# A change to a kernel

A Trainium2 kernel in raw Bass. Each change is traced through the code before it is run; then its result is given, and at the end why.

## The inputs

From the reference program:

~~~python
kernel_name = 'mk_prb_d1_jaxref_r8_1df775'
_drawn_inputs = setup_inputs
def setup_inputs(seed: int=0):
    np.random.seed(seed)
    _w = jnp.asarray
    def _L0_attn_setup():
        import jax, jax.numpy as jnp
        import numpy as np
        B, T, D, H = (4, 256, 128, 16)
        HD = D // H
        EPS = 1e-05
        NEG = 10000000000.0
        key = jax.random.key(seed)
        k1, k2, k3 = jax.random.split(key, 3)
        return {'target': jax.random.normal(k1, (B, T, D), dtype=jnp.float32), 'w_qkv': jax.random.normal(k2, (D, 3 * D), dtype=jnp.float32) * 0.02, 'w_proj': jax.random.normal(k3, (D, D), dtype=jnp.float32) * (0.02 / np.sqrt(24.0)), 'b_proj': jnp.zeros((D,), dtype=jnp.float32), 'ln_gamma': jnp.ones((D,), dtype=jnp.float32), 'ln_beta': jnp.zeros((D,), dtype=jnp.float32)}
    _L0_attn_in = _L0_attn_setup()
    def _L0_ffn_setup():
        import jax, jax.numpy as jnp
        import numpy as np
        E, D, MULT, K = (8, 128, 4, 2)
        B, S = (4, 256)
        H = MULT * D
        key = jax.random.key(seed)
        k0, k1, k2, k3 = jax.random.split(key, 4)
        x = jax.random.normal(k0, (B, S, D), dtype=jnp.float32)
        Wr = jax.random.normal(k1, (E, D), dtype=jnp.float32) * D ** (-0.5)
        W1 = jax.random.normal(k2, (E, D, H), dtype=jnp.float32) * D ** (-0.5)
        b1 = jnp.zeros((E, H), dtype=jnp.float32)
        W2 = jax.random.normal(k3, (E, H, D), dtype=jnp.float32) * H ** (-0.5)
        b2 = jnp.zeros((E, D), dtype=jnp.float32)
        return {'x': x, 'Wr': Wr, 'W1': W1, 'b1': b1, 'W2': W2, 'b2': b2}
    _L0_ffn_in = _L0_ffn_setup()
    _d = {'L0_attn_target': _L0_attn_in['target'], 'L0_attn_w_qkv': _L0_attn_in['w_qkv'], 'L0_attn_w_proj': _L0_attn_in['w_proj'], 'L0_attn_b_proj': _L0_attn_in['b_proj'], 'L0_attn_ln_gamma': _L0_attn_in['ln_gamma'], 'L0_attn_ln_beta': _L0_attn_in['ln_beta'], 'L0_ffn_Wr': _L0_ffn_in['Wr'], 'L0_ffn_W1': _L0_ffn_in['W1'], 'L0_ffn_b1': _L0_ffn_in['b1'], 'L0_ffn_W2': _L0_ffn_in['W2'], 'L0_ffn_b2': _L0_ffn_in['b2']}
    _x0 = _d['L0_attn_target']
    _d['L0_attn_target'] = jax.random.normal(jax.random.fold_in(jax.random.key(seed), 1), (32, 256, 128), dtype=_x0.dtype)
    del _x0
    return _d
def setup_inputs(seed=0):
    import zlib
    import numpy as np
    out = dict(_drawn_inputs(seed))
    spreads = {'L0_attn_b_proj': (0.0, 0.1),
     'L0_attn_ln_gamma': (1.0, 0.2),
     'L0_attn_ln_beta': (0.0, 0.1),
     'L0_ffn_b1': (0.0, 0.544),
     'L0_ffn_b2': (0.0, 0.371)}
    factors = {'L0_attn_w_qkv': 8.0, 'L0_attn_w_proj': 8.0}
    for name, (base, spread) in spreads.items():
        noise = np.random.default_rng([zlib.crc32(name.encode()), seed]).standard_normal(out[name].shape)
        drawn = base * np.exp(spread * noise) if base else spread * noise
        out[name] = jnp.asarray(drawn.astype(out[name].dtype))
    for name, factor in factors.items():
        out[name] = (out[name] * factor).astype(out[name].dtype)
    return out
~~~

## The kernel

This version passes the check below. Parts that the changes do not touch are left out, as marked.

~~~python
from contextlib import ExitStack
import concourse.bass as bass
from concourse import mybir
F32 = mybir.dt.float32
F16 = mybir.dt.float16
BF16 = mybir.dt.bfloat16
I32 = mybir.dt.int32
U32 = mybir.dt.uint32
ALU = mybir.AluOpType
ACT = mybir.ActivationFunctionType
AX = mybir.AxisListType
P = 128
def attention_and_moe(nc, x, w_qkv, w_proj, b_proj, gamma, beta, w_router, w1, b1, w2, b2, out):
    B, T, D = x.shape
    E, _, HID = w1.shape
    H = 16
    HD = D // H
    QT = T // P
    NT = B * QT
    HC = HID // P
    G, J = 4, 4
    ROWS = P // J
    SHIFT_ROW = 3
    LN_EPS = 1e-5
# ... lines 25 to 27 left out
    S = 2 * P
    NS = B * T * 2 // S + E
    SW = D + 5
    NOWHERE = float(1 << 29)
    CHUNKS = 4
    TC = NT // CHUNKS
    assert D == P and QT == 2 and HD == 8 and G * J == H and ROWS == 4 * HD
    ctx = ExitStack()
    with ctx:
        def sb(name, shape, dt=F32):
            return ctx.enter_context(nc.sbuf_tensor(name, shape, dt))
        def sem(name):
            return ctx.enter_context(nc.semaphore(name))
        qk_rows = nc.dram_tensor("qk_rows", [2, 2, P, 4, T], F16).ap()
        parts_dram = nc.dram_tensor("parts_dram", [2 * B * T + NS * S, D], F32).ap()
        x_slots = nc.dram_tensor("x_slots", [NS * S, SW], F32).ap()
# ... lines 44 to 57 stand in the diff
        beta_bc = sb("beta_bc", [P, D])
        head_edge = sb("head_edge", [P, H])
        is_edge = sb("is_edge", [P, 1])
        stats = sb("stats", [P, NT, 6])
        mean = sb("mean", [P, NT])
        var = sb("var", [P, NT])
# ... lines 64 to 72 stand in the diff
        v_aug = sb("v_aug", [P, 2, QT, H, 32])
        shift = sb("shift", [P, QT, J, G])
        shift_T = sb("shift_T", [H, T], F16)
# ... lines 76 to 84 left out
        rstd2 = sb("rstd2", [P, QT])
        y2 = sb("y2", [P, QT, D])
        PIECES = E
        piece = (pieces_f32[:, 0, :], pieces_f32[:, 1, :])
        others, place, rank, prob = (probs[:, u, 0:NT * E].rearrange("p (t e) -> p t e", e=E) for u in range(4))
        is_top16, key16 = (probs[:, 4, NT * E // 2 * u:NT * E // 2 * (u + 1)].bitcast(BF16).rearrange("p (t e) -> p t e", e=E) for u in range(2))
        pick16 = probs[:, 5, 0:NT * E].bitcast(BF16).rearrange("p (c t e) -> p c t e", c=2, e=E)
        top = sb("top", [P, 2, NT])
# ... lines 93 to 112 left out
        packed_i = sb("packed_i", [P, 2, RUNS], I32)
        slot = sb("slot", [P, 2, NT])
# ... lines 115 to 121 stand in the diff
        b2_twice = sb("b2_twice", [2, E, D])
        b2_high, b2_parts = (split[:, 4 * u:4 * u + 4, :].rearrange("p r q -> p (r q)").rearrange("p (e d) -> p e d", e=E)
# ... lines 124 to 137 left out
        wide = [ctx.enter_context(nc.psum_tensor(f"wide{i}", [P, 1024], F32)) for i in range(2)]
        logits = wide[0][:, 0:NT * E].rearrange("p (t e) -> p t e", e=E)
        bank = {n: ctx.enter_context(nc.psum_tensor(f"bank_{n}", [P, 512], F32)) for n in ("maxA", "maxB", "head", "misc")}
        x_loaded = [sem(f"x_loaded{c}") for c in range(2 * CHUNKS)]
        weights_loaded = sem("weights_loaded")
        consts = sem("consts")
        prep = sem("prep")
        var_ready = sem("var_ready")
        rstd_ready = sem("rstd_ready")
        moments_ready = sem("moments_ready")
# ... lines 148 to 160 stand in the diff
        qk_hi_ready = sem("qk_hi_ready")
        qk_high_ready = sem("qk_high_ready")
# ... lines 163 to 167 left out
        xpb_ready = sem("xpb_ready")
        st2_ready = sem("st2_ready")
# ... lines 170 to 175 stand in the diff
        fill_ready = sem("fill_ready")
        slots_filled = sem("slots_filled")
        less_top = sem("less_top")
        exp_router = sem("exp_router")
# ... lines 180 to 202 left out
        PROJECT, MAXIMA, SOFT, FINISH, LAST = range(5)
        SEND = SOFT
        STAGES = 5
        USES = [
# ... lines 207 to 209 left out
            ("maxB", "m5", MAXIMA), ("wide1", "s1", SOFT), ("misc", "oT0", FINISH),
            ("maxA", "m6", MAXIMA), ("maxB", "m7", MAXIMA), ("wide0", "s2", SOFT),
            ("misc", "oT1", FINISH), ("maxA", "m8", MAXIMA), ("maxB", "m9", MAXIMA),
            ("head", "onT", FINISH), ("wide1", "s3", SOFT), ("maxA", "m10", MAXIMA),
# ... lines 214 to 220 stand in the diff
        def has(s, stage):
            return 0 <= s - stage < B if isinstance(s, int) else True
        def use(s, what):
            name = next(n for n, w, _ in USES if w == what)
            mine = [(w, h) for n, w, h in USES if n == name]
# ... lines 226 to 237 left out
        def full(eng, s, what):
            name, before = use(s, what)
            eng.wait_ge(filled[name], before + 1)
            return buf(name), emptied[name]
# ... lines 242 to 244 left out
        def later(eng, sem_, count, when):
            if when:
                eng.wait_ge(sem_, count)
        def beyond(s, n):
            return s > n if isinstance(s, int) else True
        def steps(eng, step, after=((), ()), first_tile=None, written_out=False):
# ... lines 251 to 257 stand in the diff
            if count:
                with eng.Fori(0, count // 2) as i:
                    for k in range(2):
                        step(i * 2 + (first_whole + k), k)
            for s in range(first_whole + count, B + STAGES - 1):
                if s == B + 2 and first_tile:
                    experts = first_tile()
                step(s, s % 2)
            return experts
# ... lines 267 to 270 left out
        def tiles(eng, step, load=True, experts=None, begun=0):
# ... lines 272 to 288 left out
        def sends(s, what):
# ... lines 290 to 292 left out
            else:
                places = ("m0", "s1", "s3") if (s - TAIL) % 2 == 0 else SEND_AFTER
                begin = 2 * (TAIL - SEND) + (5 * (s - TAIL) + 1) // 2
            return [t for u, t in enumerate(range(begin, begin + len(places))) if places[u] == what and 0 <= t < NT]
        def part_of(i, low):
            w, at = 2 * (2 * i // PIECES) + low, 2 * HID * (i % (PIECES // 2))
            return w_parts[:, w, at:at + 2 * HID]
# ... lines 300 to 309 stand in the diff
            else:
                eng.wait_ge(normed_dve, g - ACT_GROUPS + 1)
        block = ctx.enter_context(nc.Block())
        @block.sync
        def _(sp):
            xt = x.rearrange("b (t p) d -> p (b t) d", p=P)
# ... lines 316 to 336 stand in the diff
                kr = qk_rows[par, 1, :, :, :].rearrange("(g jd) t q -> (jd t) g q", g=G)
                for j in range(J):
                    rows = slice(ROWS * j, ROWS * (j + 1))
                    sp.dma_start(q_diag[rows, par, gs, j, :], qr[j, :, gs, :]).then_inc(half_loaded[h], 16)
                sp.dma_start(k_cat[:, par, gs, :], kr[:, gs, :]).then_inc(half_loaded[h], 16)
            def step(s, par):
# ... lines 343 to 346 left out
                if has(s, MAXIMA):
                    b = s - MAXIMA
                    if has(s - 1, SOFT):
                        name, before = use(s - 1, "s5")
                        sp.wait_ge(filled[name], before + 1)
# ... lines 352 to 357 stand in the diff
                    sp.wait_ge(qk_high_ready, s + 1)
                    sp.nop(nofuse=True)
                    sp.dma_start(qk_rows[par, :, :, :, :].rearrange("c p t q -> p c (t q)"),
# ... lines 361 to 367 left out
                if has(s, MAXIMA):
                    b = s - MAXIMA
                    made(sp, s, "shift")
                    sp.nop(nofuse=True)
# ... lines 372 to 377 stand in the diff
            sp.wait_ge(packing, EXPERTS_PACKED)
            def tile(s, k, experts):
                quad = k % 4
                if not first(s):
                    return
                later(sp, xg_used, s * 2 - 6, beyond(s, 3))
                sp.nop(nofuse=True)
                sp.dma_start(xg[:, quad, :, :], x_slots[bass.ds(s * S, S), :].rearrange("(t p) d -> p t d", p=P)).then_inc(xg_loaded[quad], 16)
# ... lines 386 to 389 left out
            for c in range(LAST_CHUNKS):
                if c >= PART_BUFS:
                    sp.wait_ge(out_ready, c - PART_BUFS + 1)
                sp.dma_start(parts[:, c % PART_BUFS, :, :], both[:, LC * c:LC * (c + 1), :]).then_inc(parts_loaded[c % PART_BUFS], 16)
# ... lines 394 to 400 stand in the diff
            pool.memset(ident16[:, :], 0.0).then_inc(consts, 1)
            pool.memset(mask16[:, :], 0.0).then_inc(consts, 1)
            pool.memset(half[:, :], -0.5).then_inc(consts, 1)
            pool.memset(ones[:, :], 1.0).then_inc(consts, 1)
# ... lines 405 to 422 left out
            pool.iota(xn_rows[:, :, D + 1], pattern=[[2 * P, NT]], base=0, channel_multiplier=2,
                      allow_small_or_imprecise_dtypes=True).then_inc(consts, 1)
            pool.memset(xn_rows[:, :, D + 3], 1.0).then_inc(consts, 1)
            pool.iota(minus_row[:, :], pattern=[[0, 1]], base=0, channel_multiplier=-1,
# ... lines 427 to 448 stand in the diff
                                            in_=xn_rows[:, t, :], in_offset=None).then_inc(sent[t % 2], 16)
            def mask(s, u):
# ... lines 451 to 462 left out
            def step(s, par):
                if isinstance(s, int) and s == SEND:
                    pool.wait_ge(slots_filled, 256)
                    pool.wait_ge(route, ROUTE_DONE)
                for _, what, stage_ in USES:
                    if what[0] == "s" and what != "shift" and has(s, SOFT):
                        mask(s, int(what[1:]))
                    for t in sends(s, what):
# ... lines 471 to 481 stand in the diff
            def tile(s, k, experts):
                if second(s):
                    of = (k - 2) % DEST_BUFS
                    pool.wait_ge(y_ready, s * 2 - 2)
                    pool.nop(nofuse=True)
                    for t in range(2):
                        pool.indirect_dma_start(out=parts_dram, out_offset=bass.IndirectOffsetOnAxis(ap=dest[:, of, t:t + 1].bitcast(U32), axis=0),
                                                in_=y[:, of % Y_BUFS, t, :], in_offset=None).then_inc(placed[of], 16)
            tiles(pool, tile, load=False)
        @block.scalar
        def _(act):
            act.dma_start(wqkv[:, :], w_qkv).then_inc(weights_loaded, 16)
            act.dma_start(wp[:, :], w_proj).then_inc(weights_loaded, 16)
            act.dma_start(wr[:, :], w_router).then_inc(weights_loaded, 16)
# ... lines 496 to 530 stand in the diff
                        pass
                    elif what == "qk":
                        ps, _ = full(act, s, what)
# ... lines 534 to 539 left out
                    elif what in ("o0", "o1"):
                        ps, empty = full(act, s, what)
                        half_ = int(what[1:])
                        act.activation(o_T[:, 2 * half_:2 * half_ + 2, :], ps[:, :], ACT.Copy).then_inc(empty, 1)
                    elif what == "onT":
                        copy(s, what, o_nT[:, :], T)
                    elif what == "shift":
# ... lines 547 to 554 stand in the diff
            def hidden(s, par, e, half_):
                act.wait_ge(h_filled, s * 2 + (half_ + 1))
                for c in range(HC // 2 * half_, HC // 2 * (half_ + 1)):
                    act.activation(hT[:, par, c, :], wide[par][:, S * c:S * (c + 1)], ACT.Gelu,
                                   bias=b1_all[:, bass.ds(e, 1), c:c + 1].rearrange("p a b -> p (a b)")).then_inc(h_ready, 1)
# ... lines 560 to 563 left out
            def tile(s, k, experts):
# ... lines 565 to 574 left out
                if second(s):
# ... lines 576 to 580 left out
                    for t in range(2):
                        act.activation(y[:, of % Y_BUFS, t, :], bank[("head", "maxB")[par]][:, D * t:D * (t + 1)], ACT.Copy,
                                       scale=chosen[:, of, t, 0:1]).then_inc(y_ready, 1)
            def first_tile():
                act.wait_ge(expert_weights, 32)
                act.wait_ge(packing, EXPERTS_PACKED)
# ... lines 587 to 592 stand in the diff
                act.wait_ge(out_ready, c + 1)
                act.dma_start(out.rearrange("b (t p) d -> p (b t) d", p=P)[:, LC * c:LC * (c + 1), :],
                              x_all[:, LC * c:LC * (c + 1), :]).then_inc(out_stored, 16)
            act.wait_ge(out_stored, 16 * LAST_CHUNKS)
        @block.vector
        def _(dve):
            V = nc.vector
            dve.wait_ge(consts, 23)
            V.tensor_reduce(is_edge[:, :], head_edge[:, :], axis=AX.X, op=ALU.max).then_inc(prep, 1)
            dve.wait_ge(prep, 1)
            V.tensor_scalar(split[:, 7, :], split[:, 7, :], is_edge[:, :], SHIFT_UNIT, ALU.add, ALU.mult).then_inc(prep, 1)
            def normalise_group(g):
# ... lines 605 to 642 stand in the diff
                route_count += 1
                ins.then_inc(route, 1)
# ... lines 645 to 649 left out
            def picks():
                nonlocal route_count
                then(V.tensor_copy(order16[:, :], order[:, :]))
                dve.wait_ge(logits_filled, 1)
                for c in range(2):
                    of = (logits, others)[c]
                    then(V.tensor_reduce(top[:, c, :], of[:, :, :], axis=AX.X, op=ALU.max))
                    then(V.tensor_tensor(is_top16[:, :, :], of[:, :, :], over_experts(top[:, c, :]), ALU.is_equal))
                    then(V.tensor_tensor(key16[:, :, :], is_top16[:, :, :], over_tiles(order16[:, :], NT), ALU.mult))
                    then(V.tensor_reduce(best[:, c, :], key16[:, :, :], axis=AX.X, op=ALU.max))
                    then(V.tensor_tensor(pick16[:, c, :, :], over_tiles(order16[:, :], NT), over_experts(best[:, c, :]), ALU.is_equal))
                    if c == 0:
                        then(V.scalar_tensor_tensor(out=others[:, :, :].rearrange("p t e -> p (t e)"),
                                                    in0=pick16[:, 0, :, :].rearrange("p t e -> p (t e)"), scalar=-FAR,
                                                    in1=wide[0][:, 0:NT * E], op0=ALU.mult, op1=ALU.add))
                assert route_count == ROUTE_PICKED + 1, route_count
# ... lines 666 to 739 left out
            def low_parts(s):
                ps, empty = full(dve, s, "qk")
                dve.wait_ge(qk_hi_ready, s + 1)
                V.tensor_tensor(split[:, 2:6:3, :], ps[:, :].rearrange("p (c q) -> p c q", c=2),
                                split[:, 0:5:4, :], ALU.subtract).then_inc(empty, 1)
                V.tensor_copy(split[:, 1:7:5, :], split[:, 0:5:4, :]).then_inc(qk_high_ready, 1)
            def add_and_measure(s):
                b = s - FINISH
                ps, empty = full(dve, s, "proj")
                dve.wait_ge(xpb_ready, b * 1 + 1)
                V.tensor_tensor(x2[:, :, :], ps[:, 0:QT * D].rearrange("p (t d) -> p t d", t=QT), xpb[:, :, :], ALU.add).then_inc(empty, 1)
                made(dve, s, "proj")
                for t in range(QT):
                    V.bn_stats(st2[:, t, :], x2[:, t, :]).then_inc(st2_ready, 1)
                dve.wait_ge(st2_ready, b * 2 + 2)
                dve.nop(nofuse=True)
                for t in range(QT):
                    V.bn_aggr(mv2[:, t, :], st2[:, t, :]).then_inc(mv2_ready, 1)
                dve.wait_ge(mv2_ready, b * 3 + 2)
# ... lines 759 to 774 stand in the diff
                        pass
                    elif what[0] == "m":
                        maximum(s, int(what[1:]))
                    elif what == "qk":
                        low_parts(s)
                    elif what[:2] == "oT":
                        normalise(s, int(what[2:]))
                        if what == "oT1" and isinstance(s, int) and s == B + 1:
                            split_b2()
                    elif what == "proj":
                        for i in pieces(s - 1) if isinstance(s, int) else ():
                            low_piece(i)
                        add_and_measure(s)
                    if what == LAST_AFTER and has(s, LAST):
                        last(s)
                if isinstance(s, int) and s == FINISH:
                    pack_experts()
# ... lines 792 to 812 left out
            def tile(s, k, experts):
                quad = k % 4
                par = quad % 2
                if first(s):
                    dve.wait_ge(xg_loaded[quad], (s - quad) * 4 + 16)
                    V.scalar_tensor_tensor(out=chosen[:, k, :, :], in0=xg[:, quad, :, D + 4:D + 5].to_broadcast([P, 2, 2]),
                                           scalar=padded_experts[:, bass.ds(s + 2, 1)], in1=xg[:, quad, :, D + 2:D + 4],
                                           op0=ALU.not_equal, op1=ALU.mult).then_inc(choosing, 1)
                    dve.wait_ge(choosing, s + 1)
                    V.tensor_tensor(chosen[:, k, :, :], chosen[:, k, :, :], xg[:, quad, :, D:D + 2], ALU.add).then_inc(xg_used, 1)
                    dve.wait_ge(xg_T_high, s + 1)
                    V.tensor_tensor(xgT[:, par, 1, :], bank[("maxA", "misc")[par]][:, 0:S], xgT[:, par, 0, :], ALU.subtract).then_inc(xg_T_ready, 1)
                    later(dve, placed[k], (s - k) * 4, beyond(s, DEST_BUFS - 1))
                    dve.wait_ge(xg_used, s * 2 + 1)
                    V.tensor_tensor(dest[:, k, :], chosen[:, k, :, 1], spare_row[:, bass.ds(s * 2, 2)], ALU.min).then_inc(xg_used, 1)
# ... lines 828 to 835 stand in the diff
                dve.wait_ge(parts_loaded[c % PART_BUFS], 16 * (c // PART_BUFS + 1))
                V.tensor_tensor(mine[:, :, 0:D], mine[:, :, 0:D], mine[:, :, D:2 * D], ALU.add).then_inc(parts_added, 1)
                dve.wait_ge(parts_added, c + 1)
                V.tensor_tensor(here, here, mine[:, :, 0:D], ALU.add).then_inc(out_ready, 1)
        @block.tensor
        def _(pe):
            M = nc.tensor.matmul
# ... lines 843 to 866 stand in the diff
                    for c in range(2):
                        last = M(wide[1][:, 512 * n_:512 * (n_ + 1)], counting[:, :], pick16[:, c, :, :].rearrange("p t e -> p (t e)"),
                                 start=(c == 0), stop=(c == 1))
                last.then_inc(route_counts, 1)
            def step(s, par):
# ... lines 872 to 896 left out
                def values(half_, of, count):
# ... lines 898 to 900 left out
                    for n_ in range(2):
                        g = 2 * half_ + n_
                        for kt in range(QT):
                            for j in range(J):
# ... lines 905 to 909 left out
                                last = M(dst, v_aug[:, of, kt, J * g + j, :], p_, start=(kt == 0), stop=(kt == 1),
                                         skip_group_check=True)
                    last.then_inc(fill_, 1)
# ... lines 913 to 925 stand in the diff
                    if t == 0:
                        made(pe, s, "o1")
                    for g in range(G):
                        last = nc.tensor.transpose(ps[:, P * g:P * (g + 1)], o_T[:, g, P * t:P * (t + 1)], ident[:, :])
# ... lines 930 to 950 left out
                for _, what, stage_ in USES:
# ... lines 952 to 970 left out
                    else:
                        {"qk": project_qk, "v": project_v, "shift": transpose_shifts,
                         "onT": transpose_normed, "proj": project_out}[what]()
# ... lines 974 to 980 stand in the diff
                e_2, e_1 = expert_of(experts, k, 2), expert_of(experts, k, 0)
                if first(s):
                    pe.wait_ge(xg_loaded[quad], (s - quad) * 4 + 16)
                    later(pe, xg_T_ready, s - 1, beyond(s, 1))
                    for t in range(2):
                        last = nc.tensor.transpose(bank[("maxA", "misc")[par]][:, P * t:P * (t + 1)], xg[:, quad, t, 0:D], ident[:, :])
# ... lines 987 to 1010 left out
            def first_tile():
# ... lines 1012 to 1014 left out
                pe.wait_ge(packing, EXPERTS_PACKED)
# ... lines 1016 to 1021 stand in the diff
_INS = {
# ... lines 1023 to 1040 left out
~~~

## The check

Each version is built for the chip and then run in the instruction-level simulator with its race detector on. The run must end, and the outputs must be finite and agree with the reference within bounds. A version can fail by a data race, a semaphore race, a deadlock, NaN or inf, wrong values, a read of memory that it has not written, or a refusal by the build. The simulator fills memory that was never written with NaN and refuses most reads of bytes that still belong to an earlier tile.

## Change 1, to the kernel above

~~~diff
--- before.py
+++ after.py
@@ -44,14 +44,15 @@
         x_all = sb("x_all", [P, NT, D])
         xn_rows = sb("xn_rows", [P, NT, SW])
         xn_all = xn_rows[:, :, 0:D]
-        xnT_all = sb("xnT_all", [P, NT * P])
+        xnT16 = sb("xnT16", [P, B, 2, T], F16)
         ident = sb("ident", [P, P])
         ident16 = sb("ident16", [P, P], F16)
         mask16 = sb("mask16", [P, P], F16)
         wqkv = sb("wqkv", [P, 3 * D])
         wp = sb("wp", [P, D])
+        w16 = sb("w16", [P, 2, 3 * D], F16)
         wr = sb("wr", [E, D])
-        wrT = sb("wrT", [P, 32])
+        wr16 = sb("wr16", [P, 2, E], F16)
         xgT_raw = sb("xgT_raw", [P, 4 * P])
         bproj_bc = sb("bproj_bc", [P, D])
         gamma_bc = sb("gamma_bc", [P, D])
@@ -64,9 +65,9 @@
         dev = sb("dev", [P, NT])
         rstd = sb("rstd", [P, NT])
         half = sb("half", [P, TC])
+        eps = sb("eps", [P, TC])
         offset = sb("offset", [P, NT])
         pieces_f32 = sb("pieces_f32", [P, 2, 8 * D])
-        xbT = sb("xbT", [P, 2, T])
         split = sb("split", [P, 2 * 4, T], F16)
         k_cat = sb("k_cat", [P, 2, G, T], F16)
         q_diag = sb("q_diag", [P, 2, G, J, T], F16)
@@ -115,7 +116,7 @@
         slot_i = sb("slot_i", [P, NT, 2], U32)
         fill = sb("fill", [P, NS * S // P // 16, SW])
         past = fill[:, :, :].rearrange("p r d -> p (r d)")[:, 0:NS * E].rearrange("p (t e) -> p t e", e=E)
-        w_parts = xnT_all[:, 0:2 * E * HID].bitcast(F16).rearrange("p (w x) -> p w x", w=4)
+        w_parts = xnT16[:, :, :, :].rearrange("p b w q -> p (b w q)").rearrange("p (w x) -> p w x", w=4)
         w1_parts = w_parts[:, 0:2, :].rearrange("p w (e h) -> p w e h", e=E)
         w2_parts = w_parts[:, 2:4, :].rearrange("p w (e c d) -> p w e c d", e=E, c=HC)
         b1_all = sb("b1_all", [P, E, HC])
@@ -148,13 +149,16 @@
         normed_act = sem("normed_act")
         normed_dve = sem("normed_dve")
         xnT_filled = sem("xnT_filled")
-        xnT_ready = sem("xnT_ready")
+        x_high = sem("x_high")
+        x_low = sem("x_low")
+        w_high = sem("w_high")
+        w_low = sem("w_low")
         wrT_filled = sem("wrT_filled")
-        wrT_ready = sem("wrT_ready")
+        wr_high = sem("wr_high")
+        wr_low = sem("wr_low")
         logits_filled = sem("logits_filled")
         filled = {n: sem(f"filled_{n}") for n in ("wide0", "wide1", "maxA", "maxB", "head", "misc")}
         emptied = {n: sem(f"emptied_{n}") for n in filled}
-        xbT_ready = sem("xbT_ready")
         piece_loaded = [sem(f"piece_loaded{u}") for u in range(2)]
         piece_high = sem("piece_high")
         piece_low = sem("piece_low")
@@ -170,6 +174,7 @@
         mv2_ready = sem("mv2_ready")
         rstd2_ready = sem("rstd2_ready")
         y2_ready = sem("y2_ready")
+        y2_scaled = sem("y2_scaled")
         offset_ready = sem("offset_ready")
         res_ready = sem("res_ready")
         expert_weights = sem("expert_weights")
@@ -214,7 +219,7 @@
             ("wide0", "s4", SOFT), ("maxB", "m11", MAXIMA), ("head", "o0", SOFT),
             ("misc", "shift", MAXIMA), ("wide1", "s5", SOFT), ("head", "proj", FINISH),
         ]
-        LAST_AFTER, COPY_AFTER, SUM_AFTER, SEND_AFTER = "shift", "m8", "s0", ("m0", "s2")
+        LAST_AFTER, SUM_AFTER, SEND_AFTER = "shift", "s0", ("m0", "s2")
         TAIL = 24
         assert (TAIL - STAGES + 1) % 2 == 0
         SCORES = [(0, (0,)), (0, (1,)), (1, (0, 1)), (0, (2,)), (0, (3,)), (1, (2, 3))]
@@ -251,7 +256,7 @@
             experts = None
             first_whole = STAGES - 1 if not written_out else TAIL
             count = TAIL - first_whole
-            for s in range(first_whole):
+            for s in range(1, first_whole):
                 step(s, s % 2)
                 for other in after[s] if s < len(after) else ():
                     other()
@@ -300,10 +305,20 @@
         def second(s):
             return s >= 2 if isinstance(s, int) else True
         GROUPS = NT // 4
-        ACT_GROUPS = 10
+        ACT_GROUPS = 12
+        ROUTER_SCALE = 64.0
+        BETA_PARTS = 8
         ROUTE_PICKED = 11
         EXPERTS_PACKED = 16
         ROUTE_DONE = 38
+        MOMENTS = [(0, 8), (8, 16), (16, 32), (32, 48), (48, 64)]
+        assert NT == 64 and 4 * ACT_GROUPS == MOMENTS[-1][0]
+        EARLY_AFTER = 4
+        TRANSPOSED = ("maxA", "maxB", "head")
+        def transposed(g):
+            return bank[TRANSPOSED[g % 3]]
+        def part_of_group(g, w):
+            return xnT16[:, 2 * g:2 * g + 2, w, :]
         def wait_normed(eng, g):
             if g < ACT_GROUPS:
                 eng.wait_ge(normed_act, g + 1)
@@ -316,21 +331,20 @@
             for c in range(2 * CHUNKS):
                 cols = slice(c * TC // 2, (c + 1) * TC // 2)
                 sp.dma_start(x_all[:, cols, :], xt[:, cols, :]).then_inc(x_loaded[c], 16)
-            sp.wait_ge(fill_ready, 1)
-            xs = x_slots.rearrange("(c p r) d -> c p (r d)", c=16, p=P)
-            for c in range(16):
-                sp.dma_start(xs[c, :, :], fill[:, :, :].rearrange("p r d -> p (r d)")).then_inc(slots_filled, 16)
-            with nc.allow_non_contiguous_dma(reason="biases by hidden unit, once"):
-                sp.dma_start(b1_all[:, :, :], b1.rearrange("e (c p) -> p e c", p=P)).then_inc(expert_weights, 16)
-            sp.dma_start(b2_twice[:, :, :], b2.rearrange("(o e) d -> o e d", o=1).to_broadcast([2, E, D])).then_inc(expert_weights, 16)
             def load_piece(i):
                 w = w1[2 * i:2 * i + 2].rearrange("e p h -> p e h") if i < PIECES // 2 else \
                     w2[2 * i - PIECES:2 * i + 2 - PIECES].rearrange("e (c p) d -> p (e c) d", p=P)
                 sp.dma_start(piece[i % 2].rearrange("p (a b) -> p a b", b=w.shape[2]), w).then_inc(piece_loaded[i % 2], 16)
-            sp.wait_ge(logits_filled, 1)
-            for i in range(2):
-                load_piece(i)
-            sp.wait_ge(consts, 28)
+            def fill_slots():
+                sp.wait_ge(fill_ready, 1)
+                xs = x_slots.rearrange("(c p r) d -> c p (r d)", c=16, p=P)
+                for c in range(16):
+                    sp.dma_start(xs[c, :, :], fill[:, :, :].rearrange("p r d -> p (r d)")).then_inc(slots_filled, 16)
+                with nc.allow_non_contiguous_dma(reason="biases by hidden unit, once"):
+                    sp.dma_start(b1_all[:, :, :], b1.rearrange("e (c p) -> p e c", p=P)).then_inc(expert_weights, 16)
+                sp.dma_start(b2_twice[:, :, :], b2.rearrange("(o e) d -> o e d", o=1).to_broadcast([2, E, D])).then_inc(expert_weights, 16)
+                for i in range(2):
+                    load_piece(i)
             def load_half(b, par, h):
                 gs = slice(2 * h, 2 * h + 2)
                 qr = qk_rows[par, 0, :, :, :].rearrange("(g j d) t q -> j (d t) g q", g=G, j=J)
@@ -352,6 +366,8 @@
                     sp.wait_ge(rows_stored, b * 16 + 16)
                     sp.nop(nofuse=True)
                     load_half(b, 1 - par, 1)
+                if isinstance(s, int) and s == MAXIMA:
+                    fill_slots()
                 if has(s, PROJECT):
                     made(sp, s, "qk")
                     sp.nop(nofuse=True)
@@ -372,6 +388,8 @@
                     for j in range(J):
                         row = ROWS * j + SHIFT_ROW
                         sp.dma_start(q_diag[row:row + 1, 1 - par, :, j, :], shift_T[G * j:G * (j + 1), :]).then_inc(shift_loaded, 16)
+            sp.wait_ge(consts, 29)
+            step(0, 0)
             steps(sp, step)
             for u in range(2):
                 sp.wait_ge(sent[u], 32 * (NT // 2))
@@ -394,7 +412,7 @@
         @block.gpsimd
         def _(pool):
             pool.memset(head_edge[:, :], 0.0).then_inc(consts, 1)
-            pool.memset(wrT[:, :], 0.0).then_inc(consts, 1)
+            pool.memset(eps[:, :], LN_EPS).then_inc(consts, 1)
             pool.memset(padded_experts[:, :], 0.0).then_inc(consts, 1)
             pool.memset(split[:, :, :], 0.0).then_inc(consts, 1)
             pool.memset(ident[:, :], 0.0).then_inc(consts, 1)
@@ -427,22 +445,26 @@
                       allow_small_or_imprecise_dtypes=True).then_inc(consts, 1)
             pool.iota(spare_row[:, :], pattern=[[P, NS * 2]], base=2 * B * T, channel_multiplier=1,
                       allow_small_or_imprecise_dtypes=True).then_inc(consts, 1)
-            for c in range(CHUNKS):
+            pool.memset(fill[:, :, :], 0.0).then_inc(consts, 1)
+            pool.wait_ge(consts, 24)
+            pool.memset(fill[:, :, D + 1], NOWHERE).then_inc(fill_ready, 1)
+            pool.memset(q_diag[:, 0, :, :, :], 0.0).then_inc(consts, 1)
+            for c, (begin, end) in enumerate(MOMENTS):
                 pool.wait_ge(var_ready, c + 1)
-                cols = slice(c * TC, (c + 1) * TC)
-                pool.tensor_tensor(rstd[:, cols], var[:, cols], half[:, :], ALU.pow).then_inc(rstd_ready, 1)
-                if c == 0:
-                    pool.memset(fill[:, :, :], 0.0).then_inc(consts, 1)
-                    pool.wait_ge(consts, 24)
-                    pool.memset(fill[:, :, D + 1], NOWHERE).then_inc(fill_ready, 1)
-                if c < 2:
-                    pool.memset(q_diag[:, c, :, :, :], 0.0).then_inc(consts, 1)
+                pool.tensor_tensor(rstd[:, begin:end], var[:, begin:end], half[:, 0:end - begin], ALU.pow).then_inc(rstd_ready, 1)
+                if c == 1:
+                    pool.wait_ge(w_high, 1)
+                    pool.tensor_tensor(w16[:, 1, :], wqkv[:, :], w16[:, 0, :], ALU.subtract).then_inc(w_low, 1)
+                    pool.memset(q_diag[:, 1, :, :, :], 0.0).then_inc(consts, 1)
                 elif c == 2:
                     pool.memset(v_aug[:, :, :, :, :], 0.0).then_inc(consts, 1)
                     pool.wait_ge(consts, 27)
                     pool.memset(v_aug[:, :, :, :, HD:HD + 1], 1.0).then_inc(consts, 1)
-            wait_normed(pool, ACT_GROUPS - 1)
-            wait_normed(pool, GROUPS - 1)
+            for c in range(BETA_PARTS):
+                tiles_ = slice(NT // BETA_PARTS * c, NT // BETA_PARTS * (c + 1))
+                wait_normed(pool, 2 * c + 1)
+                pool.tensor_tensor(x_all[:, tiles_, :], x_all[:, tiles_, :],
+                                   beta_bc[:, :].rearrange("p (o d) -> p o d", o=1).to_broadcast([P, NT // BETA_PARTS, D]), ALU.add).then_inc(offset_ready, 1)
             def send_tile(t):
                 for c in range(2):
                     pool.indirect_dma_start(out=x_slots, out_offset=bass.IndirectOffsetOnAxis(ap=slot_i[:, t, c:c + 1], axis=0),
@@ -471,11 +493,13 @@
                         send_tile(t)
                     if what == SUM_AFTER and has(s, FINISH):
                         sums(s)
+                if has(s, LAST):
+                    b = s - LAST
+                    pool.wait_ge(y2_scaled, b * QT + QT)
+                    mine = x_all[:, b * QT:(b + 1) * QT, :]
+                    pool.tensor_tensor(mine, mine, y2[:, :, :], ALU.add).then_inc(res_ready, 1)
                 if has(s, FINISH):
                     b = s - FINISH
-                    mine = x_all[:, bass.ds(b * QT, QT), :]
-                    pool.tensor_tensor(mine, mine, beta_bc[:, :].rearrange("p (o d) -> p o d", o=1).to_broadcast([P, QT, D]),
-                                       ALU.add).then_inc(offset_ready, 1)
                     pool.wait_ge(mv2_ready, b * 3 + 3)
                     pool.tensor_tensor(rstd2[:, :], mv2[:, :, 1], half[:, 0:QT], ALU.pow).then_inc(rstd2_ready, 1)
             steps(pool, step, written_out=True)
@@ -496,35 +520,23 @@
             act.dma_start(bproj_bc[:, :], b_proj.rearrange("(o d) -> o d", o=1).to_broadcast([P, D])).then_inc(weights_loaded, 16)
             act.dma_start(gamma_bc[:, :], gamma.rearrange("(o d) -> o d", o=1).to_broadcast([P, D])).then_inc(weights_loaded, 16)
             act.dma_start(beta_bc[:, :], beta.rearrange("(o d) -> o d", o=1).to_broadcast([P, D])).then_inc(weights_loaded, 16)
+            act.wait_ge(weights_loaded, 96)
+            act.activation(w16[:, 0, :], wqkv[:, :], ACT.Copy).then_inc(w_high, 1)
             act.wait_ge(wrT_filled, 1)
-            act.activation(wrT[:, 0:E], bank["head"][:, 0:E], ACT.Copy).then_inc(wrT_ready, 1)
-            def copy_group(g):
+            act.activation(wr16[:, 0, :], bank["head"][:, 0:E], ACT.Copy, scale=ROUTER_SCALE).then_inc(wr_high, 1)
+            def high_group(g):
                 act.wait_ge(xnT_filled, g + 1)
-                act.activation(xnT_all[:, g * (4 * P):(g + 1) * (4 * P)], bank[("maxA", "maxB")[g % 2]][:, :], ACT.Copy).then_inc(xnT_ready, 1)
-            for g in range(GROUPS):
-                if g < ACT_GROUPS:
-                    act.wait_ge(moments_ready, g // (GROUPS // CHUNKS) + 1)
-                    for t in range(4 * g, 4 * g + 4):
-                        ins = act.activation(xn_all[:, t, :], x_all[:, t, :], ACT.Identity, bias=offset[:, t:t + 1], scale=rstd[:, t:t + 1])
-                    ins.then_inc(normed_act, 1)
-                if g > 0:
-                    copy_group(g - 1)
-            copy_group(GROUPS - 1)
+                act.activation(part_of_group(g, 0), transposed(g)[:, :].rearrange("p (b q) -> p b q", b=2), ACT.Copy).then_inc(x_high, 1)
             def exp_of_logits():
                 act.wait_ge(less_top, 2)
-                act.activation(prob[:, :, :], prob[:, :, :], ACT.Exp).then_inc(exp_router, 1)
-                act.activation(top[:, 1, :], top[:, 1, :], ACT.Exp).then_inc(exp_router, 1)
+                act.activation(prob[:, :, :], prob[:, :, :], ACT.Exp, scale=1.0 / ROUTER_SCALE).then_inc(exp_router, 1)
+                act.activation(top[:, 1, :], top[:, 1, :], ACT.Exp, scale=1.0 / ROUTER_SCALE).then_inc(exp_router, 1)
             def copy(s, what, dst, cols, rows=P, scale=1.0):
                 ps, empty = full(act, s, what)
                 act.activation(dst, ps[0:rows, 0:cols], ACT.Copy, scale=scale).then_inc(empty, 1)
             def exp(s, u):
                 ps, empty = full(act, s, f"s{u}")
                 act.activation(probs[:, u, :], ps[:, :], ACT.Exp, scale=SCALE).then_inc(empty, 1)
-            def copy_in(s, par):
-                if has(s - 1, MAXIMA):
-                    full(act, s - 1, "v")
-                act.activation(xbT[:, par, :], xnT_all[:, bass.ds(s * T, T)], ACT.Copy).then_inc(xbT_ready, 1)
-            act.wait_ge(xnT_ready, GROUPS)
             def step(s, par):
                 for _, what, stage_ in USES:
                     if not has(s, stage_):
@@ -547,8 +559,12 @@
                         copy(s, what, shift_T[:, :], T, rows=H, scale=1.0 / SHIFT_UNIT)
                     elif what[0] == "s":
                         exp(s, int(what[1:]))
-                    if what == COPY_AFTER and has(s, PROJECT):
-                        copy_in(s, par)
+                if has(s, LAST):
+                    b = s - LAST
+                    act.wait_ge(rstd2_ready, b * 1 + 1)
+                    act.wait_ge(y2_ready, b * QT + QT)
+                    for t in range(QT):
+                        act.activation(y2[:, t, :], y2[:, t, :], ACT.Copy, scale=rstd2[:, t:t + 1]).then_inc(y2_scaled, 1)
                 for i in pieces(s):
                     act.wait_ge(piece_loaded[i % 2], 16 * (i // 2 + 1))
                     act.activation(part_of(i, 0), piece[i % 2], ACT.Copy).then_inc(piece_high, 1)
@@ -587,6 +603,18 @@
                 experts = experts_of(act, 0)
                 tile(0, 0, experts)
                 return experts
+            for g in range(GROUPS):
+                if g < ACT_GROUPS:
+                    if 4 * g in [begin for begin, _ in MOMENTS]:
+                        act.wait_ge(moments_ready, [begin for begin, _ in MOMENTS].index(4 * g) + 1)
+                    for t in range(4 * g, 4 * g + 4):
+                        ins = act.activation(xn_all[:, t, :], x_all[:, t, :], ACT.Identity, bias=offset[:, t:t + 1], scale=rstd[:, t:t + 1])
+                    ins.then_inc(normed_act, 1)
+                if g > 0:
+                    high_group(g - 1)
+                if g == EARLY_AFTER:
+                    step(0, 0)
+            high_group(GROUPS - 1)
             experts = steps(act, step, after=((), (exp_of_logits,)), first_tile=first_tile)
             tiles(act, tile, experts=experts, begun=1)
             for c in range(LAST_CHUNKS):
@@ -605,38 +633,44 @@
                 for t in range(4 * g, 4 * g + 4):
                     ins = V.tensor_scalar(xn_all[:, t, :], x_all[:, t, :], mean[:, t:t + 1], rstd[:, t:t + 1], ALU.subtract, ALU.mult)
                 ins.then_inc(normed_dve, 1)
-            def offsets(c):
-                cols = slice(c * TC, (c + 1) * TC)
-                dve.wait_ge(rstd_ready, c + 1)
-                V.scalar_tensor_tensor(out=offset[:, cols], in0=mean[:, cols], scalar=-1.0, in1=rstd[:, cols],
-                                       op0=ALU.mult, op1=ALU.mult).then_inc(moments_ready, 1)
-            count = 2
-            for c in range(CHUNKS):
-                for h in range(2):
-                    dve.wait_ge(x_loaded[2 * c + h], 16)
-                    for t in range(c * TC + h * TC // 2, c * TC + (h + 1) * TC // 2):
-                        V.bn_stats(stats[:, t, :], x_all[:, t, :]).then_inc(prep, 1)
-                count += TC
-                dve.wait_ge(prep, count)
-                cols = slice(c * TC, (c + 1) * TC)
+            def low_group(g):
+                dve.wait_ge(x_high, g + 1)
+                V.tensor_tensor(part_of_group(g, 1), transposed(g)[:, :].rearrange("p (b q) -> p b q", b=2), part_of_group(g, 0),
+                                ALU.subtract).then_inc(x_low, 1)
+            def low_router():
+                dve.wait_ge(wr_high, 1)
+                V.scalar_tensor_tensor(out=wr16[:, 1, :], in0=bank["head"][:, 0:E], scalar=ROUTER_SCALE, in1=wr16[:, 0, :],
+                                       op0=ALU.mult, op1=ALU.subtract).then_inc(wr_low, 1)
+            def tiles_moments(begin, end):
+                for t in range(begin, end):
+                    if t % 8 == 0:
+                        dve.wait_ge(x_loaded[t // 8], 16)
+                    V.bn_stats(stats[:, t, :], x_all[:, t, :]).then_inc(prep, 1)
+            prep_count = 2
+            def moments(c):
+                nonlocal prep_count
+                begin, end = MOMENTS[c]
+                cols = slice(begin, end)
+                prep_count += end - begin
+                dve.wait_ge(prep, prep_count)
                 me, mo, se, so = (stats[:, cols, k] for k in (1, 4, 2, 5))
-                V.tensor_tensor(mean[:, cols], me, mo, ALU.add).then_inc(prep, 1)
                 V.tensor_tensor(dev[:, cols], me, mo, ALU.subtract).then_inc(prep, 1)
                 V.tensor_tensor(var[:, cols], se, so, ALU.add).then_inc(prep, 1)
-                dve.wait_ge(prep, count + 3)
+                V.tensor_tensor(mean[:, cols], me, mo, ALU.add).then_inc(prep, 1)
+                dve.wait_ge(prep, prep_count + 1)
                 V.tensor_tensor(dev[:, cols], dev[:, cols], dev[:, cols], ALU.mult).then_inc(prep, 1)
-                V.tensor_scalar(mean[:, cols], mean[:, cols], 0.5, None, ALU.mult).then_inc(prep, 1)
-                dve.wait_ge(prep, count + 5)
+                dve.wait_ge(prep, prep_count + 4)
                 V.scalar_tensor_tensor(out=var[:, cols], in0=dev[:, cols], scalar=D / 4.0, in1=var[:, cols],
                                        op0=ALU.mult, op1=ALU.add).then_inc(prep, 1)
-                dve.wait_ge(prep, count + 6)
-                V.tensor_scalar(var[:, cols], var[:, cols], 1.0 / D, LN_EPS, ALU.mult, ALU.add).then_inc(var_ready, 1)
-                count += 6
-                if c > 0:
-                    offsets(c - 1)
-            offsets(CHUNKS - 1)
-            for g in range(ACT_GROUPS, GROUPS):
-                normalise_group(g)
+                dve.wait_ge(prep, prep_count + 5)
+                V.scalar_tensor_tensor(out=var[:, cols], in0=var[:, cols], scalar=1.0 / D, in1=eps[:, 0:end - begin],
+                                       op0=ALU.mult, op1=ALU.add).then_inc(var_ready, 1)
+                prep_count += 5
+            def offsets(c):
+                cols = slice(*MOMENTS[c])
+                dve.wait_ge(rstd_ready, c + 1)
+                V.scalar_tensor_tensor(out=offset[:, cols], in0=mean[:, cols], scalar=-0.5, in1=rstd[:, cols],
+                                       op0=ALU.mult, op1=ALU.mult).then_inc(moments_ready, 1)
             route_count = 0
             def then(ins):
                 nonlocal route_count
@@ -759,16 +793,10 @@
                 V.tensor_scalar(mv2[:, :, 1], mv2[:, :, 1], LN_EPS, None, ALU.add).then_inc(mv2_ready, 1)
             def last(s):
                 b = s - LAST
+                later(dve, res_ready, b * 1, beyond(s, LAST))
                 for t in range(QT):
                     V.scalar_tensor_tensor(out=y2[:, t, :], in0=x2[:, t, :], scalar=mv2[:, t, 0:1], in1=gamma_bc[:, :],
                                            op0=ALU.subtract, op1=ALU.mult).then_inc(y2_ready, 1)
-                dve.wait_ge(rstd2_ready, b * 1 + 1)
-                dve.wait_ge(offset_ready, b * 1 + 1)
-                for t in range(QT):
-                    dve.wait_ge(y2_ready, b * 2 + (t + 1))
-                    mine = x_all[:, bass.ds(b * QT + t, 1), :].rearrange("p a d -> p (a d)")
-                    V.scalar_tensor_tensor(out=mine, in0=y2[:, t, :], scalar=rstd2[:, t:t + 1], in1=mine,
-                                           op0=ALU.mult, op1=ALU.add).then_inc(res_ready, 1)
             def step(s, par):
                 for _, what, stage_ in USES:
                     if not has(s, stage_):
@@ -828,8 +856,45 @@
                 if hides(s):
                     low_hidden(s - 1, 1 - par, 0)
                     low_hidden(s - 1, 1 - par, 1)
-            steps(dve, step, after=((picks,), (places,)), first_tile=lambda: tile(0, 0, None))
+            tiles_moments(0, 8)
+            moments(0)
+            tiles_moments(8, 12)
+            low_router()
+            offsets(0)
+            tiles_moments(12, 16)
+            moments(1)
+            tiles_moments(16, 24)
+            offsets(1)
+            tiles_moments(24, 32)
+            moments(2)
+            low_group(0)
+            tiles_moments(32, 40)
+            offsets(2)
+            low_group(1)
+            tiles_moments(40, 48)
+            moments(3)
+            low_group(2)
+            tiles_moments(48, 56)
+            offsets(3)
+            low_group(3)
+            step(0, 0)
+            tiles_moments(56, 64)
+            moments(4)
+            low_group(4)
+            dve.wait_ge(rstd_ready, 5)
+            cols = slice(*MOMENTS[4])
+            V.tensor_scalar(mean[:, cols], mean[:, cols], 0.5, None, ALU.mult).then_inc(prep, 1)
+            prep_count += 1
+            dve.wait_ge(prep, prep_count)
+            for g in range(ACT_GROUPS, GROUPS):
+                normalise_group(g)
+                low_group(g - ACT_GROUPS + 5)
+            for g in range(GROUPS - ACT_GROUPS + 5, GROUPS):
+                low_group(g)
+            picks()
+            steps(dve, step, after=((), (places,)), first_tile=lambda: tile(0, 0, None))
             tiles(dve, tile, load=False, begun=1)
+            dve.wait_ge(res_ready, B)
             for c in range(LAST_CHUNKS):
                 mine = parts[:, c % PART_BUFS, :, :]
                 here = x_all[:, LC * c:LC * (c + 1), :]
@@ -843,24 +908,15 @@
             pe.wait_ge(weights_loaded, 96)
             pe.wait_ge(consts, 23)
             nc.tensor.transpose(bank["head"][:, 0:E], wr[:, :], ident[0:E, 0:E]).then_inc(wrT_filled, 1)
-            pe.wait_ge(wrT_ready, 1)
+            PRODUCTS = ((0, 0), (0, 1), (1, 0))
             def router(g):
-                pe.wait_ge(xnT_ready, g + 1)
+                pe.wait_ge(x_low, g + 1)
                 for t in range(4 * g, 4 * g + 4):
-                    last = M(logits[:, t, :], xnT_all[:, P * t:P * (t + 1)], wrT[:, 0:E], start=True, stop=True, skip_group_check=True)
+                    for n_, (xp, wp_) in enumerate(PRODUCTS):
+                        last = M(logits[:, t, :], xnT16[:, t // 2, xp, P * (t % 2):P * (t % 2 + 1)], wr16[:, wp_, :],
+                                 start=(n_ == 0), stop=(n_ == 2), skip_group_check=True)
                 if g == GROUPS - 1:
                     last.then_inc(logits_filled, 1)
-            for g in range(GROUPS):
-                wait_normed(pe, g)
-                if g > 1:
-                    pe.wait_ge(xnT_ready, g - 1)
-                ps = bank[("maxA", "maxB")[g % 2]]
-                for u in range(4):
-                    last = nc.tensor.transpose(ps[:, P * u:P * (u + 1)], xn_all[:, 4 * g + u, :], ident[:, :])
-                last.then_inc(xnT_filled, 1)
-                if g > 0:
-                    router(g - 1)
-            router(GROUPS - 1)
             def count_picks():
                 pe.wait_ge(route, ROUTE_PICKED + 1)
                 for n_, counting in enumerate((after16, ones16)):
@@ -913,13 +969,16 @@
                 def project_qk():
                     ps, fill_ = room(pe, s, "qk")
                     for c in range(2):
-                        last = M(ps[:, T * c:T * (c + 1)], wqkv[:, D * c:D * (c + 1)], xnT_all[:, bass.ds(s * T, T)], start=True, stop=True)
+                        for n_, (wp_, xp) in enumerate(PRODUCTS):
+                            last = M(ps[:, T * c:T * (c + 1)], w16[:, wp_, D * c:D * (c + 1)],
+                                     xnT16[:, bass.ds(s, 1), xp, :].rearrange("p a q -> p (a q)"), start=(n_ == 0), stop=(n_ == 2))
                     last.then_inc(fill_, 1)
                 def project_v():
-                    pe.wait_ge(xbT_ready, s * 1)
                     ps, fill_ = room(pe, s, "v")
                     for t in range(QT):
-                        last = M(ps[:, D * t:D * (t + 1)], xbT[:, 1 - par, P * t:P * (t + 1)], wqkv[:, 2 * D:3 * D], start=True, stop=True)
+                        for n_, (xp, wp_) in enumerate(PRODUCTS):
+                            last = M(ps[:, D * t:D * (t + 1)], xnT16[:, bass.ds(s - 1, 1), xp, P * t:P * (t + 1)].rearrange("p a q -> p (a q)"),
+                                     w16[:, wp_, 2 * D:3 * D], start=(n_ == 0), stop=(n_ == 2))
                     last.then_inc(fill_, 1)
                 def transpose_sums(t):
                     ps, fill_ = room(pe, s, f"oT{t}")
@@ -974,7 +1033,6 @@
             def all_emptied(names):
                 for name in names:
                     pe.wait_ge(emptied[name], B * sum(n == name for n, _, _ in USES))
-            PRODUCTS = ((0, 0), (0, 1), (1, 0))
             def tile(s, k, experts):
                 quad = k % 4
                 par = quad % 2
@@ -1016,6 +1074,23 @@
                 experts = experts_of(pe, 0)
                 tile(0, 0, experts)
                 return experts
+            for g in range(GROUPS):
+                wait_normed(pe, g)
+                if g > 2:
+                    pe.wait_ge(x_low, g - 2)
+                elif g == 2:
+                    pe.wait_ge(wr_low, 1)
+                for u in range(4):
+                    last = nc.tensor.transpose(transposed(g)[:, P * u:P * (u + 1)], xn_all[:, 4 * g + u, :], ident[:, :])
+                last.then_inc(xnT_filled, 1)
+                if g > 0:
+                    if g == 1:
+                        pe.wait_ge(wr_low, 1)
+                    router(g - 1)
+                if g == EARLY_AFTER - 1:
+                    pe.wait_ge(w_low, 1)
+                    step(0, 0)
+            router(GROUPS - 1)
             experts = steps(pe, step, after=((), (count_picks,)), first_tile=first_tile)
             all_emptied(filled)
             tiles(pe, tile, experts=experts, begun=1)
~~~

### Trace

1. The hunks in order.
 - Buffers: `xnT_all`, `wrT` and `xbT` go; `xnT16`, `w16`, `wr16` and `eps` come. `w_parts` becomes a view of `xnT16`.
 - Semaphores: `xnT_ready`, `wrT_ready`, `xbT_ready` go; `x_high`, `x_low`, `w_high`, `w_low`, `wr_high`, `wr_low`, `y2_scaled` come.
 - `steps` starts at 1; `step(0, 0)` is called separately. `ACT_GROUPS` is 12, and `MOMENTS` replaces the equal chunks.
 - SP: slot filling and bias loads move into `fill_slots()`; the wait on `consts` goes from 28 to 29.
 - Pool: the `wrT` memset becomes one of `eps`; the fill memsets and `q_diag[:, 0]` move ahead of the loop; the low part of `w16` and the beta sums appear, and `y2` is added in LAST.
 - ACT: high parts, scaled router weights, scaling of `y2`, early step.
 - DVE: low parts, regrouped moments, `last` shortened.
 - PE: three fp16 products for router, qk and v; transposes rotate over three banks; early step.

2. Group pipeline. Does a transpose overwrite a bank before its low part was read? Group 3 reuses `maxA` and PE waits `x_low >= 1`; group 15 waits `x_low >= 13`, the release of group 12 in the same bank. Group 2 takes `head`, where the router transpose sits, and waits `wr_low`, after both readers of that transpose. `low_group(g)` waits `x_high >= g + 1`, so the DVE read follows the ACT read. This closes.

3. Moments. `prep_count` starts at 2; tiles 0 to 7 bring 10. `dev` makes 11, `var` 12, `mean` 13; `wait_ge(prep, prep_count + 1)` covers `dev`. The square makes 14 and `prep_count + 4` waits for it; the scaled sum makes 15 and `+ 5` waits for it. The next call adds 8, reaching 23, exactly what tiles 8 to 15 give. The call for 16 to 32 begins at 28 and waits 44. `mean` is left as a sum: `offsets` uses -0.5, and tiles 48 to 63 are halved before `normalise_group`. `eps` has 16 columns, equal to the longest chunk, and its memset lies before `consts` 23, for which DVE waits. This closes.

4. Does the early step form a cycle? PE calls `step(0, 0)` at g = 3, after `router(2)`, which needs `x_low >= 3`. DVE issues `low_group(2)` before its own `step(0, 0)`, and that needs `x_high >= 3`, made by ACT at g = 3. ACT enters its step after group 4, whose tile 16 needs `moments_ready >= 3`; DVE issues `offsets(2)` earlier. `w_low` needs `w_high` and `var_ready >= 2`, both earlier. These four engines show no cycle here. The bank of "qk" is in left-out lines, so its separation from the rotating banks is not judged.

5. New operands. `w_parts` takes 4 * 4096 halves; `xnT16` has 32 * 2 * 256 = 16384 halves, the same 32 KiB as the removed fp32 tile. Pool's `w16` subtraction and beta addition read SBUF only, which respects the Trainium skill's PSUM page, where GpSimd has no PSUM access. `xnT16` parts are written through `part_of_group`, batches 2g and 2g + 1, before `x_low`. Beta part c waits for group 2c + 1: c = 5 needs `normed_act >= 12`, and c = 6 needs `normed_dve >= 2`. Legal and ordered as far as printed.

6. The count of `consts`. SP now says:
 `sp.wait_ge(consts, 29)` and then `step(0, 0)`.
 Does the semaphore reach 29? The opening memset of `wrT` is replaced by one of `eps`, one increment for one, so that prefix keeps its count. Line numbers shift by 18 at both ends of the left-out part of Pool's prologue, so nothing was inserted there.

7. Some of that prologue is not printed, so the prefix must come from the waits. After the prefix come `pool.memset(fill[:, :, :], 0.0).then_inc(consts, 1)` and `pool.wait_ge(consts, 24)`, guarding the overwrite of `fill[:, :, D + 1]`. DVE and PE wait 23 for the constants. Prefix 23 therefore makes the fill memset number 24. Continuing:
 - `q_diag[:, 0]`: 25.
 - c = 1, `q_diag[:, 1]`: 26.
 - c = 2, `v_aug` zeros: 27, matched by `pool.wait_ge(consts, 27)` before the ones overwrite them.
 - `v_aug` ones: 28.
 c = 0, 3 and 4 add nothing to `consts`; their increments go to `rstd_ready`.

8. Does the old code contradict the count? There the fill was 24, two `q_diag` memsets gave 25 and 26, and `v_aug` 27 and 28; SP waited 28. The list of increments after the prefix has the same length now: one fill, two halves, two `v_aug` writes. If the prefix held 24, the waits at 24 and 27 would each be met before the very memset they guard. No changed line on another engine increments `consts`. The added increments of ACT, DVE and PE go to other names. The maximum is 28, and 29 is never met.

9. Consequence. SP's queue stops after the x loads. Its `step(0, 0)` would store `qk_rows` and start the row loads; neither `rows_stored` nor `half_loaded` moves. `fill_slots()` runs inside SP's step at `s == MAXIMA`, so `slots_filled` stays 0, and Pool's `pool.wait_ge(slots_filled, 256)` cannot pass either. The experts' loads `piece_loaded` hang on it too. The other engines get through normalisation and some early steps and then starve.

10. Remaining place, LAST. DVE writes `y2` after `res_ready >= b`, ACT scales after `y2_ready` and `rstd2_ready`, Pool adds after `y2_scaled >= 2b + 2`, and DVE ends with `res_ready >= B`. Those counts are consistent: two increments per batch in `y2_ready` and `y2_scaled`, one in `res_ready`.

11. Weighing. The SP wait is certain on every schedule and precedes all attention traffic. No race was found in the printed work that runs before it; the bank of "qk" stays unprinted. The forecast is a hang, with SP waiting for `consts` to reach 29 while the increments end at 28.

Verdict before the run: it deadlocks (chance of passing: 4 in 100).

### Result

The version deadlocked.

~~~text
DeadlockException: Deadlock detected!
simulate(): machine quiescent with 42 timeline(s) still parked — deadlock:
  core 0 I-2204: parked on SemWait { wait: SyncWait { sync_type: semaphore, id: 130, ant_name: Some("filled_misc"), wait_mode: sem_ge_imm, wait_value: Some(2), wait_reg: None }, receive_overhead_ns: 4 }
  core 0 I-3786: parked on SemWait { wait: SyncWait { sync_type: semaphore, id: 127, ant_name: Some("filled_maxA"), wait_mode: sem_ge_imm, wait_value: Some(1), wait_reg: None }, receive_overhead_ns: 7 }
  core 0 I-5419: parked on SemWait { wait: SyncWait { sync_type: semaphore, id: 144, ant_name: Some("half_loaded0"), wait_mode: sem_ge_imm, wait_value: Some(80), wait_reg: None }, receive_overhead_ns: 29 }
[cut]
~~~

## Trying a fix

Steps 6 to 9 of the trace found this fault: `consts` ends at 28 and SP waits for 29. The message's `half_loaded0` at 80 is five increments of 16 from one `load_half`, which SP never issues; `filled_maxA` 1 and `filled_misc` 2 likely starve behind it. The message is cut.

~~~diff
--- before.py
+++ after.py
@@ -389,5 +389,5 @@
                         row = ROWS * j + SHIFT_ROW
                         sp.dma_start(q_diag[row:row + 1, 1 - par, :, j, :], shift_T[G * j:G * (j + 1), :]).then_inc(shift_loaded, 16)
-            sp.wait_ge(consts, 29)
+            sp.wait_ge(consts, 28)
             step(0, 0)
             steps(sp, step)
~~~

At 28 SP passes once the fill, both `q_diag` halves and both `v_aug` memsets are done, so the row loads still follow the zeroing of `q_diag`. The patch adds no increment and no space. The risk is a fault that the hang hid: `fill_slots` no longer waits for `logits_filled`, and `last` no longer waits for `rstd2_ready` before `mv2` is rewritten; left-out waits likely order both. A pass is likelier than not. Chance of passing: 80 in 100.

The patched version failed with a data race.

~~~text
RaceCondition: Single-core race (core 0)
WRITE(x2) without proper synchronization with prior op READ(x2) which is DVE instruction #263, but this WRITE is only synchronized with DVE instructions through #262.
Prior Instruction I-4044 : DVE TensorScalarPtr wait:S[res_ready]>=R[DVE_tmp_3973] out=[dt.float32@y2_set:[[256, 128], [1, 128]]] in=[dt.float32@x2_set:[[256, 128], [1, 128]], dt.float32@mv2_set:[[4, 128], [1, 1]], dt.float32@gamma_bc_set:[[128, 128], [1, 128]]] op0=AluOpType.subtract reverse0=False op1=AluOpType.mult reverse1=False apply_transpose=False is_tensor_scalar_addr=False is_scalar_tensor_tensor=True is_tensor_tensor_scan=False negate_second_output=False  update:S[y2_ready]++1
[cut]
~~~

### A second try, on top of the first

The first fault is gone: the run passes the wait on `consts` and shows a race that the hang hid. DVE instruction #263 reads `x2` in the `scalar_tensor_tensor` of `last`, and a later DVE write of `x2`, the `tensor_tensor` of `add_and_measure`, is synchronised only through #262. That write uses the single `x2` buffer for the next batch. Change 1 removed from `last` the waits on `y2_ready`, which had covered both reads, because the scaling moved to ACT. The message is cut after the reader. The same hunk dropped the wait on `rstd2_ready`, which had ordered Pool's read of `mv2[:, :, 1]`, and its wait on `mv2_ready`, before the next `bn_aggr`; only left-out waits could still order those. Both waits must stand between the reads and `add_and_measure`, and the end of `last` supplies them.

~~~diff
--- before.py
+++ after.py
@@ -798,4 +798,6 @@
                     V.scalar_tensor_tensor(out=y2[:, t, :], in0=x2[:, t, :], scalar=mv2[:, t, 0:1], in1=gamma_bc[:, :],
                                            op0=ALU.subtract, op1=ALU.mult).then_inc(y2_ready, 1)
+                dve.wait_ge(rstd2_ready, b * 1 + 1)
+                dve.wait_ge(y2_ready, b * 2 + 2)
             def step(s, par):
                 for _, what, stage_ in USES:
~~~

`last` makes two increments of `y2_ready` per batch, so 2b + 2 covers both reads of `x2` and `mv2`. Pool makes `rstd2_ready` b + 1 at the end of its preceding step, which needs nothing from the current DVE step, so no cycle appears. The next increments of both names come after these waits. Some risk remains in the expert stage and in left-out lines, which this run did not reach. Chance of passing: 80 in 100.

The patched version passed the check.

The pass confirms 28 and the order on `x2`; no chip ran it. It adds more order than was shown to be needed: the message names only `x2`, so "Both waits must stand" is unproven. "only left-out waits" is false: `dve.wait_ge(xpb_ready, b * 1 + 1)` is printed, and only its increment is left out.

## Why change 1 failed

A `wait_ge` above the total of all increments is never met. The rule comes from the code; before the change, SP's threshold of 28 equalled the total.

The second fault has its own rule: the race detector asks that the reads of a buffer's old contents be ordered before the next write, here between two instructions of one engine. No run here shows whether a chip would give wrong values from it. Before the change, `last` waited on `y2_ready` for its own result, which also ordered its reads of `x2`.

A chip would hang on the first fault as well, since the sum is fixed by the code; the Trainium skill's page on debugging hangs lists unsatisfiable semaphore waits as a cause.

The trace in hindsight. The forecast of a deadlock was right. Steps 7 and 8 decided it, and they hold. The prefix is inferred from waits because part of Pool's prologue is left out; the patched version's 28 agrees with it. Step 10 checked only counts: it missed that removing the `y2_ready` waits from DVE's `last` left its reads of `x2` unordered before the next write in `add_and_measure`. The patched version adds that wait. The doubt on the bank of "qk" in step 4 rested on left-out lines; the patched version keeps the early step and passes.

To carry over. When memsets that count on a shared semaphore are moved and a consumer's threshold is changed, sum every increment again and compare with the new threshold; when work moves to another engine, check what else its removed waits were ordering.
